# A change to a kernel

A Trainium2 kernel in raw Bass for eight cores. Each change is traced through the code before it is run; then its result is given, and at the end why.

## The inputs

The reference program's inputs, by name, type and shape, before any split over the cores:

~~~text
L0_attn_x: float32 [1, 2048, 128]
L0_attn_theta_log: float32 [64]
L0_attn_nu_log: float32 [64]
L0_attn_gamma_log: float32 [64]
L0_attn_B_re: float32 [64, 128]
L0_attn_B_im: float32 [64, 128]
L0_attn_C_re: float32 [128, 64]
L0_attn_C_im: float32 [128, 64]
L0_attn_D: float32 [128]
L0_ffn_W_qkv: float32 [128, 384]
L0_ffn_b_qkv: float32 [384]
L0_ffn_W_gate: float32 [128, 8]
L0_ffn_b_gate: float32 [8]
L0_ffn_W_experts: float32 [8, 128, 128]
L0_ffn_b_experts: float32 [8, 128]
L1_attn_w_qkv: float32 [128, 3072]
L1_attn_w_out: float32 [1024, 128]
L1_ffn_W1: float32 [128, 512]
L1_ffn_b1: float32 [512]
L1_ffn_W2: float32 [512, 128]
L1_ffn_b2: float32 [128]
~~~

## The kernel

This version passes the check below. Parts that the changes do not touch are left out, as marked.

~~~python
from contextlib import ExitStack
import numpy as np
import concourse.bass as bass
import concourse.mybir as mybir
FP32 = mybir.dt.float32
BF16 = mybir.dt.bfloat16
I32 = mybir.dt.int32
ALU = mybir.AluOpType
ACT = mybir.ActivationFunctionType
AX = mybir.AxisListType
NCORES = 8
P = 128
S, D = 2048, 128
HALF = 16
GLOB = 64
OWN = (S - GLOB) // NCORES
WIN = HALF + OWN
NQ = GLOB + WIN
REST = S - WIN
NCOL = S + GLOB
CH = 512
NC = S // CH
# ... lines 23 to 27 left out
NE = 8
H0, HD0 = 16, 8
NP0 = H0 // 2
# ... lines 31 to 35 left out
BLOCKS = 2
BG = GLOB // NCORES // BLOCKS
BQ = OWN // BLOCKS
# ... lines 39 to 41 left out
GQ = GLOB + HALF
assert BG + BQ == P
TILES = [slice(0, P)] + [slice(GQ + BQ * b - BG, GQ + BQ * (b + 1)) for b in range(BLOCKS)]
QT = len(TILES)
NQP = QT * P
NEG = -1.0e30
BIG = 3.0e38
# ... lines 49 to 60 stand in the diff
KPS = 2
SPP = NT // KPS
NSTEP = NP0 * SPP
UNITS = [(kc, t) for kc in range(NC) for t in range(5)]
NU = len(UNITS)
# ... lines 66 to 78 stand in the diff
    EXTRA.setdefault(_s, []).append(_job)
def lay_out_jobs():
    groups = []
    for p in range(1, NP0):
        for kc in range(NC):
# ... lines 84 to 90 stand in the diff
        jobs.append(("scan", 0, n))
        if n == TURN_LAG:
            jobs.append(("turn_left", 0, 0))
    def next_group():
# ... lines 95 to 117 stand in the diff
JOBS, PRE, BESIDE = lay_out_jobs()
FIRST_SCAN = [job[0] for job in JOBS].index("scan")
LAST_SCAN = max(j for j, job in enumerate(JOBS) if job[0] == "scan")
SCALAR_KINDS = ("u",)
# ... lines 122 to 125 left out
def drains(j):
    return sum(drained_by(i) == drained_by(j) for i in range(j + 1))
# ... lines 128 to 130 left out
def job_index(kind, p, at=0):
    return JOBS.index((kind, p, at))
def build(nc):
    def dram(name, shape, dt=FP32, kind="ExternalInput"):
        return nc.dram_tensor(name, shape, dt, kind=kind).ap()
# ... lines 136 to 147 left out
    be_in = dram("be_in", [NE, D])
    wqkv1_in = dram("wqkv1_in", [D, 3 * H1 * HD1])
    wout_in = dram("wout_in", [H1 * HD1, D])
    W1_in = dram("W1_in", [D, NI * P])
    b1_in = dram("b1_in", [P, NI])
    W2_in = dram("W2_in", [NI * P, D])
    b2_in = dram("b2_in", [D])
# ... lines 155 to 161 stand in the diff
            return ctx.enter_context(nc.sbuf_tensor(name, shape, dt))
        def sem(name):
            return ctx.enter_context(nc.semaphore(name))
        x_res = sb("x_res", [P, QT, D])
        ident = sb("ident", [P, P])
        xqT = sb("xqT", [P, NQ])
        gate_sb = sb("gate_sb", [P, QT, D])
# ... lines 169 to 189 left out
        kop = cut(NP0 * S // 2).bitcast(BF16).rearrange("p (a n) -> p a n", a=NP0)
# ... lines 191 to 205 left out
        xT = sb("xT", [P, NCOL])
        partsK = sb("partsK", [P, 3, S], BF16)
        partsQ = sb("partsQ", [P, 3, NQ], BF16)
        qleft = sb("qleft", [P, 3, H0, NLEFT], BF16)
        blocks = sb("blocks", [P, H0], BF16)
        qop = sb("qop", [P, NP0, NQ], BF16)
        qneg = sb("qneg", [P, LEFT], BF16)
        NPROBS, NPT = 4, 3
# ... lines 214 to 221 stand in the diff
        w_in = sb("w_in", [P, NCOL])
        state = w_in
        NSLOT = 5
        p1 = rot_x[:, 0:NSLOT * 2 * KW].rearrange("p (s g n) -> p s g n", s=NSLOT, g=2)
        st_cos = sb("st_cos", [P, NQ])
        st_sin = sb("st_sin", [P, NQ])
        outT0 = sb("outT0", [P, 2, NQ])
# ... lines 229 to 232 left out
        prm = sb("prm", [P, 3])
# ... lines 234 to 244 left out
        wg_sb = sb("wg_sb", [P, NE])
        bg_all = sb("bg_all", [P, NE])
        we_sb = sb("we_sb", [P, NE, D])
        be_sb = sb("be_sb", [NE + 1, D])
        logits = sb("logits", [P, QT, NE])
        gmax = sb("gmax", [P, QT])
        gsum = sb("gsum", [P, QT])
        gates = sb("gates", [P, QT, NE])
# ... lines 253 to 255 left out
        combT = sb("combT", [NE + 1, NQP])
# ... lines 257 to 264 left out
        left_rows = sb("left_rows", [2, P], BF16)
# ... lines 266 to 269 left out
        ps = ctx.enter_context(nc.psum_tensor("ps", [P, 8, CH], FP32))
# ... lines 271 to 273 left out
        def ring(j):
            return ps[:, ring_bank(j), :]
        SCAN_BANKS = 3
        def scan_bank(n):
            return ps[:, n % SCAN_BANKS, :]
        consts_made = sem("consts_made")
        ident_made = sem("ident_made")
        av_zeroed = sem("av_zeroed")
        vst_ones = sem("vst_ones")
        rows_zeroed = sem("rows_zeroed")
# ... lines 284 to 289 stand in the diff
        x_loaded = [sem(f"x_loaded{g}") for g in range(NC)]
        xres_loaded = sem("xres_loaded")
        prm_loaded = sem("prm_loaded")
        w0_loaded = sem("w0_loaded")
        gw_loaded = sem("gw_loaded")
# ... lines 295 to 307 left out
        filled = sem("filled")
        act_drained = sem("act_drained")
        dve_drained = sem("dve_drained")
        xq_made = sem("xq_made")
        hi_done = sem("hi_done")
        mid_done = sem("mid_done")
        lo_done = sem("lo_done")
        qleft_made = sem("qleft_made")
        q_stored = sem("q_stored")
        q_loaded = sem("q_loaded")
        ones_loaded = sem("ones_loaded")
        k_loaded = [sem(f"k_loaded{p}") for p in range(NP0)]
        k_half_loaded = sem("k_half_loaded")
        left_loaded = sem("left_loaded")
        gate_steps = sem("gate_steps")
        gate_max = sem("gate_max")
        gexp_in = sem("gexp_in")
        gexp_done = sem("gexp_done")
# ... lines 326 to 333 left out
        ring_filled = sem("ring_filled")
        ring_drained = sem("ring_drained")
        scan_filled = sem("scan_filled")
        scan_copied = sem("scan_copied")
# ... lines 338 to 344 left out
        gate0_steps = sem("gate0_steps")
        stats1_done = sem("stats1_done")
        std1_done = sem("std1_done")
        rstd1_done = sem("rstd1_done")
# ... lines 349 to 359 stand in the diff
            nth[kind, c] = (n, seen[eng], b)
        drained = {"act": act_drained, "dve": dve_drained}
        def bank(kind, c):
            return ps[:, nth[kind, c][2], :]
        def before(n):
            same = [m for m in range(n) if pre[m][2] == pre[n][2]]
            return pre[same[-1]] if same else None
        XG = [list(range(0, 5))] + [list(range(4 * g + 1, 4 * g + 5)) for g in range(1, NC)]
        LEVELS = S.bit_length() - 1
        EARLY = (NP0 - 1) * 2 * HD0
# ... lines 370 to 380 stand in the diff
        def part_of(m, a):
            return partsQ[:, a, :] if m == 0 else partsK[:, 2 - a, CH * (m - 1):CH * m]
        def flat(a):
            return a[:, :, :].rearrange("p t d -> p (t d)")
        def layer0_sync(sp):
            for g in range(NC):
                sp.dma_start(x_sb[:, 4 * g + 1:4 * g + 5, :],
                             x_in[CH * g:CH * (g + 1), :].rearrange("(t p) d -> p t d", p=P))\
                  .then_inc(x_loaded[g], 16)
                if g == 0:
# ... lines 391 to 425 stand in the diff
            sp.wait_ge(filled, nth["xT", NC - 1][0] + 1)
            sp.dma_start(decay, keep_in.rearrange("(a n) -> a n", a=1).broadcast_to([P, NCOL])).then_inc(keep_loaded, 16)
            sp.dma_start(we_sb[:, :, :], we_in.rearrange("e d f -> d e f")).then_inc(moe_loaded, 16)
            sp.dma_start(be_sb[0:NE, :], be_in).then_inc(moe_loaded, 16)
            sp.dma_start(be_sb[NE:NE + 1, :], bv_in).then_inc(moe_loaded, 16)
            sp.dma_start(x_res[0:GLOB, 0, :], x_in[S:NCOL, :]).then_inc(xres_loaded, 16)
            for t, tokens in enumerate(TILES):
                first = max(tokens.start, GLOB)
# ... lines 434 to 439 left out
            sp.dma_start(b2_all[:, :], b2_in.rearrange("(a n) -> a n", a=1).broadcast_to([P, D])).then_inc(l1_loaded, 16)
# ... lines 441 to 445 left out
        def layer0_gpsimd(pool):
            pool.memset(ones[:, :], 1.0).then_inc(consts_made, 1)
# ... lines 448 to 454 left out
            pool.affine_select(out=lower[:, :, :], in_=lower[:, :, :], compare_op=ALU.is_gt, fill=0.0,
                               base=0, pattern=[[1, NE], [-1, NE]], channel_multiplier=0).then_inc(consts_made, 1)
            pool.affine_select(out=blocks[:, :], in_=blocks[:, :], compare_op=ALU.is_ge, fill=0.0,
                               base=0, pattern=[[-HD0, H0]], channel_multiplier=1).then_inc(consts_made, 1)
# ... lines 459 to 539 left out
        def layer0_scalar(act):
# ... lines 541 to 563 left out
            def high(m):
                kind, c, n = ("q", 0, NQ) if m == 0 else ("k", m - 1, CH)
                act.wait_ge(filled, nth[kind, c][0] + 1)
                act.activation(part_of(m, 0), bank(kind, c)[:, 0:n], ACT.Identity,
                               bias=bqk_col[:, min(m, 1):min(m, 1) + 1]).then_inc(hi_done, 1)
            def middle(m):
                n = NQ if m == 0 else CH
                act.wait_ge(dve_drained, nth["q", 0][1] if m == 0 else nth["k", m - 1][1])
                act.activation(part_of(m, 1), rest[:, m % 3, 0:n], ACT.Copy).then_inc(mid_done, 1)
# ... lines 573 to 584 left out
            def drain_u(j):
                c = JOBS[j][1]
                n = GLOB if c < 0 else CH
                act.wait_ge(ring_filled, j + 1)
                act.activation(rot_x[:, cols_of(c)], ring(j)[:, 0:n], ACT.Identity, scale=eprm[:, 2:3])\
                   .then_inc(ring_copied, 1)
            def copy_rows(j):
                p = JOBS[j][1]
                act.wait_ge(ring_filled, j + 1)
                act.activation(qop[64:64 + SHIFT, p, 0:LEFT], ring(j)[64:64 + SHIFT, 0:LEFT], ACT.Copy)\
                   .then_inc(rows_copied, 1)
            def drain_v(c):
                drain("v", c, vst[:, TPC * c:TPC * (c + 1), :, 0:HD0],
                      bank("v", c).rearrange("p (t h d) -> p t h d", h=H0, d=HD0))
# ... lines 599 to 613 stand in the diff
                if n >= SCAN_RING:
                    act.wait_ge(ring_drained, drains(scans[n - SCAN_RING]))
# ... lines 616 to 626 stand in the diff
                if p >= 2:
                    act.wait_ge(ring_filled, job_index("out", p - 2) + 1)
                act.activation(outT0[:, p % 2, 0:NQ], av_ps, ACT.Copy).then_inc(out_drained, 1)
            for s in range(NSTEP):
                if 0 <= s - DECAY_AT < NC + 1:
                    act.wait_ge(keep_loaded, 16)
                    cols = cols_of(s - DECAY_AT if s - DECAY_AT < NC else -1)
                    act.activation(decay[:, cols], decay[:, cols], ACT.Identity, scale=r_col[:, 0:1]).then_inc(decay_done, 1)
                p, kk = s // SPP, s % SPP
                if kk == 1 and p > 0:
                    drain_out(p - 1)
                for e in (2 * s, 2 * s + 1):
                    act.wait_ge(scores_ready, e + 1)
# ... lines 640 to 652 stand in the diff
            act.wait_ge(z_sum, 3)
            act.activation(ez[:, :, EARLY:D], attn_sb[:, :, EARLY:D], ACT.Exp, scale=-1.0).then_inc(z_exp, 1)
            act.wait_ge(stats1_done, 2 * QT + 1)
            act.activation(std[:, 0:QT], var_eps[:, 0:QT], ACT.Sqrt).then_inc(std1_done, 1)
        def layer0_tensor(pe):
            def fill_pre(n):
                kind, c, b, eng = pre[n]
                prev = before(n)
                if prev:
                    pe.wait_ge(drained[prev[3]], nth[prev[0], prev[1]][1])
# ... lines 663 to 670 left out
                elif kind == "q":
                    pe.wait_ge(w0_loaded, 2 * 16)
                    pe.wait_ge(act_drained, nth["xT", 0][1])
                    pe.matmul(to[:, 0:GLOB], w0_sb[:, 0, :], xT[:, S:NCOL], start=True, stop=True)
                    mm = pe.matmul(to[:, GLOB:NQ], w0_sb[:, 0, :], xT[:, 0:WIN], start=True, stop=True)
                elif kind == "k":
                    pe.wait_ge(act_drained, nth["xT", c][1])
                    mm = pe.matmul(to, w0_sb[:, 1, :], xT[:, cols_of(c)], start=True, stop=True)
                elif kind == "logits":
                    pe.wait_ge(gw_loaded, 2 * 16)
                    pe.wait_ge(xq_made, 2)
# ... lines 682 to 684 left out
                elif kind == "v":
                    for t in range(TPC):
                        mm = pe.matmul(to[:, P * t:P * (t + 1)], xT[:, CH * c + P * t:CH * c + P * (t + 1)],
                                       w0_sb[:, 2, :], start=True, stop=True)
                else:
                    assert False
                mm.then_inc(filled, 1)
            def max_scores(to, p, kc, t, queries=None, start=True, stop=True):
                keys = slice(CH * kc, CH * (kc + 1))
# ... lines 694 to 704 stand in the diff
                last = same_bank_before(j)
                if last is None:
                    return
                if drained_by(last) == "act":
                    pe.wait_ge(ring_copied, drains(last))
                else:
# ... lines 711 to 719 stand in the diff
                    if at < 2:
                        pe.wait_ge(dve_drained, nth["k", 2 * at][1])
                    if at == 0:
                        pe.wait_ge(qleft_made, 3)
                    pe.wait_ge(lo_done, at + 2)
                    for r in range(NPROD):
# ... lines 726 to 750 stand in the diff
                    pe.wait_ge(ident_made, 1)
                    for a in range(3):
                        cols = slice(A0 + P * a, A0 + P * (a + 1)) if a < 2 else slice(0, GLOB)
                        for first in (True, False):
                            for g in range(2):
                                rows, t = (slice(0, P), 2 * a + g) if a < 2 else (slice(GLOB * g, GLOB * (g + 1)), 4)
                                left = neg_max[rows, p, t:t + 1].broadcast_to([rows.stop - rows.start, SHIFT]) if first \
# ... lines 758 to 760 left out
                elif kind == "turn_left":
                    pe.wait_ge(joined, 2)
                    pe.wait_ge(ident_made, 1)
                    pe.matmul(ring(j)[0:2, 0:P], neg_left[:, 0:1].broadcast_to([P, 2]), ident[:, :], start=True, stop=False)
                    mm = pe.matmul(ring(j)[0:2, 0:P], left_hi[:, :], ident_bf[:, :], start=False, stop=True)
                elif kind == "out":
                    pe.wait_ge(out_drained, p + 1)
                    for t in range(QT):
                        mm = pe.matmul(ring(j)[:, GLOB * t:GLOB * (t + 1)], outT0[:, p % 2, TILES[t]], fold[:, :],
                                       start=True, stop=True)
                elif kind == "u":
# ... lines 772 to 777 stand in the diff
                        mm = pe.transpose(ring(j)[0:NE, P * t:P * (t + 1)], gates[:, t, :], ident[:, :])
                elif kind == "bias":
                    pe.wait_ge(moe_loaded, 3 * 16)
                    pe.wait_ge(ring_drained, drains(job_index("combT", 0)))
                    for t in range(QT):
                        mm = pe.matmul(ring(j)[:, P * t:P * (t + 1)], combT[:, P * t:P * (t + 1)], be_sb[:, :],
# ... lines 784 to 794 left out
                mm.then_inc(ring_filled, 1)
            def scores_T(e):
                s, i = e // 2, e % 2
                p, kt = s // SPP, KPS * (s % SPP) + i
                if kt == 0:
                    pe.wait_ge(ring_drained, drains(job_index("turn", p)))
                    pe.wait_ge(rows_copied, p + 1)
# ... lines 802 to 808 stand in the diff
            def values(s):
                p, kk = s // SPP, s % SPP
                pe.wait_ge(probs_ready, 2 * s + 2)
# ... lines 812 to 816 left out
                        mm = pe.matmul(av_ps[32 * j:32 * j + SUM, :], vst[:, KPS * kk + i, 2 * p + g, :],
                                       probs[:, (2 * s + i) % NPROBS, g, :], start=(kk == 0), stop=(kk == SPP - 1))
                mm.then_inc(probs_used, 1)
# ... lines 820 to 826 stand in the diff
                fill_pre(n)
            for n, j in enumerate(lefts):
                fill_ring(j)
                if n < len(beside_left):
                    fill_pre(beside_left[n])
            for j in range(len(lefts), PRE):
                fill_ring(j)
# ... lines 834 to 841 stand in the diff
            pe.wait_ge(av_zeroed, 1)
            for s in range(NSTEP):
                beside = list(BESIDE[s])
                last = [j for j in beside if JOBS[j][0] == "turn"]
                beside = [j for j in beside if j not in last]
                first = sum(JOBS[j][0] != "max" for j in beside)
                if first < len(beside):
# ... lines 849 to 862 left out
        def layer0_vector(dve):
# ... lines 864 to 876 left out
            def normalise(g):
# ... lines 878 to 882 left out
                for t in tiles[:-1]:
                    dve.tensor_scalar(xn_sb[:, t, :], x_sb[:, t, :], mv[:, t, 0:1], rstd[:, t:t + 1],
                                      ALU.subtract, ALU.mult).then_inc(xn_done, 1)
            def reduce_theta():
                dve.wait_ge(prm_done, 2)
                th = eprm[:, 0:1]
                dve.tensor_scalar(ang_i[:, :], th, 1.0 / (TWO_PI_HI + TWO_PI_LO), None, ALU.mult).then_inc(angle_steps, 1)
# ... lines 890 to 892 left out
                dve.scalar_tensor_tensor(out=ang[:, 1:2], in0=ang[:, 0:1], scalar=-TWO_PI_HI, in1=th,
                                         op0=ALU.mult, op1=ALU.add).then_inc(angle_steps, 1)
                dve.wait_ge(angle_steps, 3)
                dve.scalar_tensor_tensor(out=ang[:, 6:7], in0=ang[:, 0:1], scalar=-TWO_PI_LO, in1=ang[:, 1:2],
                                         op0=ALU.mult, op1=ALU.add).then_inc(angle_steps, 1)
            def halve_angle():
                dve.wait_ge(angle_steps, 4)
                dve.tensor_scalar(ang[:, 2:3], ang[:, 6:7], 0.5, None, ALU.mult).then_inc(angle_steps, 1)
                dve.wait_ge(angle_steps, 5)
                dve.scalar_tensor_tensor(out=ang[:, 7:8], in0=ang[:, 2:3], scalar=-1.0, in1=ang[:, 2:3],
                                         op0=ALU.mult, op1=ALU.max).then_inc(angle_steps, 1)
                dve.wait_ge(angle_steps, 6)
                dve.tensor_scalar(ang[:, 3:4], ang[:, 7:8], -1.0, PI_2, ALU.mult, ALU.add).then_inc(angle_steps, 1)
                dve.tensor_scalar(ang[HID:P, 2:3], ang[HID:P, 2:3], -1.0, None, ALU.mult).then_inc(angle_steps, 1)
            def remainder(m):
                kind, c, n = ("q", 0, NQ) if m == 0 else ("k", m - 1, CH)
                dve.wait_ge(hi_done, m + 1)
                if m >= 3:
                    dve.wait_ge(lo_done, m - 2)
                dve.scalar_tensor_tensor(out=rest[:, m % 3, 0:n], in0=bank(kind, c)[:, 0:n],
                                         scalar=bqk_col[:, min(m, 1):min(m, 1) + 1], in1=part_of(m, 0),
                                         op0=ALU.add, op1=ALU.subtract).then_inc(dve_drained, 1)
# ... lines 915 to 922 stand in the diff
            moments(1)
            normalise(0)
            moments(2)
# ... lines 926 to 932 left out
            dve.wait_ge(lo_done, 1)
            for a in range(3):
                dve.tensor_tensor(qleft[:, a, :, :], partsQ[:, a, LEFT:NQ].unsqueeze(1).broadcast_to([P, H0, NLEFT]),
                                  blocks[:, :].unsqueeze(2).broadcast_to([P, H0, NLEFT]), ALU.mult).then_inc(qleft_made, 1)
# ... lines 937 to 951 stand in the diff
                dve.wait_ge(ring_filled, j + 1)
                dve.tensor_reduce(to, ring(j), AX.X, ALU.max).then_inc(ring_drained, 1)
            drain_max(0)
# ... lines 955 to 960 left out
            def choose_experts():
                dve.wait_ge(gexp_done, 1)
                gstep(dve.tensor_reduce(gsum[:, :], gates[:, :, :], AX.X, ALU.add))
                gstep(dve.reciprocal(gmax[:, :], gsum[:, :]))
                gstep(dve.tensor_tensor(gates[:, :, :], gates[:, :, :], gmax[:, :].unsqueeze(2).broadcast_to([P, QT, NE]),
                                        ALU.mult))
                mine = gates[:, :, :].unsqueeze(3).broadcast_to([P, QT, NE, NE])
                other = gates[:, :, :].unsqueeze(2).broadcast_to([P, QT, NE, NE])
                gstep(dve.tensor_tensor(beats[:, :, :, :], other, mine, ALU.is_gt))
                gstep(dve.tensor_tensor(ties[:, :, :, :], other, mine, ALU.is_equal))
                dve.wait_ge(consts_made, 6)
                gstep(dve.tensor_tensor(ties[:, :, :, :].rearrange("p t e j -> p t (e j)"),
                                        ties[:, :, :, :].rearrange("p t e j -> p t (e j)"),
                                        lower[:, :, :].rearrange("p e j -> p (e j)").unsqueeze(1).broadcast_to([P, QT, NE * NE]),
                                        ALU.mult))
                gstep(dve.tensor_tensor(beats[:, :, :, :], beats[:, :, :, :], ties[:, :, :, :], ALU.add))
                gstep(dve.tensor_reduce(logits[:, :, :], beats[:, :, :, :], AX.X, ALU.add))
                dve.scalar_tensor_tensor(out=gates[:, :, :], in0=logits[:, :, :], scalar=2.0, in1=gates[:, :, :],
                                         op0=ALU.is_lt, op1=ALU.mult).then_inc(comb_done, 1)
            def join_left():
                dve.wait_ge(hi_zeroed, 2)
                dve.tensor_reduce(neg_left[:, 0:1], left_max[:, :], AX.X, ALU.max, negate=True).then_inc(joined, 1)
                dve.tensor_reduce(left_hi[:, 1:2], left_max[:, :], AX.X, ALU.max).then_inc(joined, 1)
            def join(p):
                found = scan_max[:, :] if p == 0 else tile_max[:, p, :]
                found = found.rearrange("p (k t) -> p t k", t=5)
                dve.tensor_reduce(neg_max[:, p, :], found, AX.X, ALU.max, negate=True).then_inc(joined, 1)
                dve.tensor_reduce(max_hi[:, p, :, 1], found, AX.X, ALU.max).then_inc(joined, 1)
            def z_part(cols, n):
                z = attn_sb[:, :, cols]
                dve.tensor_tensor(z, z, gate_sb[:, :, cols], ALU.add).then_inc(z_sum, 1)
                dve.wait_ge(z_sum, 2 * n + 1)
                dve.tensor_tensor(y_sb[:, :, cols], y_sb[:, :, cols], z, ALU.mult).then_inc(z_sum, 1)
            def x1_part(cols, n):
# ... lines 995 to 997 left out
                dve.tensor_scalar(e, e, 1.0, None, ALU.add).then_inc(gate0_steps, 1)
# ... lines 999 to 1001 left out
                dve.tensor_tensor(e, e, y_sb[:, :, cols], ALU.mult).then_inc(gate0_steps, 1)
                dve.wait_ge(gate0_steps, 4 * n + 3)
                dve.tensor_tensor(x_res[:, :, cols], x_res[:, :, cols], e, ALU.add).then_inc(gate0_steps, 1)
            def scan():
                dve.wait_ge(decay_done, NC + 1)
                dve.wait_ge(rot_done, 3 * len(SEGS))
                for n, (cols, phases) in enumerate(SEGS):
                    if n == 1:
                        dve.wait_ge(scan_done, 1)
# ... lines 1011 to 1029 stand in the diff
                    if kind == "max" and UNITS[at] == (NC - 1, 3):
                        dve.wait_ge(ring_drained, drains(j))
                        join(p)
                        if p == NP0 - 1:
                            scan()
                elif kind == "scan":
                    dve.wait_ge(scan_copied, at + 1)
                    dve.tensor_tensor_reduce(
                        scan_out[:, at % SCAN_RING, :], ring(j), scan_in[:, at % SCAN_RING, :], 1.0, -BIG,
                        ALU.add, ALU.max, scan_max[:, at:at + 1]).then_inc(ring_drained, 1)
                    if at == NSCAN - 1:
                        dve.wait_ge(ring_drained, drains(j))
                        join(0)
# ... lines 1043 to 1050 stand in the diff
                    dve.wait_ge(consts_made, 9)
                    dve.tensor_copy(combT[0:NE, :], ring(j)[0:NE, 0:NQP]).then_inc(ring_drained, 1)
                elif kind == "bias":
                    dve.tensor_copy(flat(gate_sb), ring(j)[:, 0:NQP]).then_inc(ring_drained, 1)
                    dve.wait_ge(ring_drained, drains(j))
                elif kind == "moe":
# ... lines 1057 to 1065 left out
                    dve.sem_inc(ring_drained, 1)
                elif kind == "y":
                    dve.tensor_copy(y_sb[:, p, :], ring(j)[:, 0:D]).then_inc(ring_drained, 1)
                    dve.wait_ge(ring_drained, drains(j))
                else:
                    if p == NP0 - 1:
                        dve.wait_ge(sum_steps, NE * QT)
# ... lines 1073 to 1075 left out
                    dve.wait_ge(ring_filled, j + 1)
                    sums = ring(j)[:, 0:QT * GLOB].rearrange("p (t g d) -> p t g d", g=2, d=32)
                    rden = rden0[:, :].rearrange("p (t g) -> p t g", g=2)
                    dve.reciprocal(rden, sums[:, :, :, HD0]).then_inc(out_rden, 1)
# ... lines 1080 to 1135 left out
        for n, (kind, c, eng) in enumerate(pre1):
# ... lines 1137 to 1172 left out
        def layer1_tensor(pe):
            def fill1(n):
# ... lines 1175 to 1200 left out
                elif kind == "v":
                    part, half = c // 2, c % 2
# ... lines 1203 to 1215 left out
            def scores(n):
# ... lines 1217 to 1222 left out
                for to, frm in (((0, KW), 0),) if b == 0 else ((((0, GLOB), 0), ((GLOB, KW), NQ - KB))):
                    for g in range(2):
                        rows = slice(HD1 * g, HD1 * (g + 1))
# ... lines 1226 to 1228 left out
            def turn(n):
# ... lines 1230 to 1397 left out
        with nc.Block() as block:
            @block.sync
            def _(sp):
# ... lines 1401 to 1403 left out
            def _(pool):
# ... lines 1405 to 1407 left out
            def _(act):
# ... lines 1409 to 1411 left out
            def _(pe):
# ... lines 1413 to 1415 left out
            def _(dve):
# ... lines 1417 to 1429 left out
        blocks.append(np.concatenate([globals_, np.concatenate([np.zeros((BQ, GLOB)), window], axis=1)]))
# ... lines 1431 to 1470 left out
    for core in range(NCORES):
# ... lines 1472 to 1479 left out
~~~

## The check

Each version is built for the chip and then run in the instruction-level simulator with its race detector on. The run must end, and the outputs must be finite and agree with the reference within bounds. A version can fail by a data race, a semaphore race, a deadlock, NaN or inf, wrong values, a read of memory that it has not written, or a refusal by the build. The simulator fills memory that was never written with NaN and refuses most reads of bytes that still belong to an earlier tile.

## Change 1, to the kernel above

~~~diff
--- before.py
+++ after.py
@@ -49,12 +49,13 @@
 TWO_PI_HI = 6.28125
 TWO_PI_LO = 0.0019353071795864769
 PI_2 = 1.5707963267948966
-Q_PART = [0, 0, 1, 1, 0, 2]
-K_PART = [2, 1, 1, 0, 0, 0]
+Q_PART = [0, 0, 1, 0, 1, 2]
+K_PART = [0, 1, 0, 2, 1, 0]
 NPROD = len(Q_PART)
-KR = NPROD * HD0
 SHIFT = 2
-KX = SHIFT + KR
+STRIDE = SHIFT + NPROD
+HALF_ROWS = STRIDE * HD0
+assert HALF_ROWS == 64
 A0, A1, LEFT = GLOB, GLOB + P, GLOB + 2 * P
 NLEFT = NQ - LEFT
 assert NLEFT * H0 == P
@@ -66,13 +67,14 @@
 SCANS = [(half, t) for half in range(NC // 2) for t in range(5)]
 NSCAN = len(SCANS)
 SCAN_RING = 4
-TURN_LAG = 2
+TURN_LAG = 3
 GROUPS_PER_KC = 3
 BEFORE_TURN, LEAD = 1, 2
-GAIN = 1
+GAIN = 2
+TURN_AFTER = 2
 EXTRA = {SPP * (p + 1) + 2: [("out", p, 0)] for p in range(NP0 - 1)}
 for _s, _job in [(2, ("u", -1, 0)), (3, ("u", 0, 0)), (4, ("u", 1, 0)), (5, ("u", 2, 0)), (6, ("u", 3, 0)),
-                 (44, ("combT", 0, 0)), (46, ("bias", 0, 0)),
+                 (40, ("logits", 0, 0)), (49, ("combT", 0, 0)), (51, ("bias", 0, 0)),
                  (NSTEP - 9, ("moe", 0, 0)), (NSTEP - 8, ("moe", 0, 1)), (NSTEP - 7, ("moe", 1, 0)), (NSTEP - 5, ("moe", 1, 1)),
                  (NSTEP - 4, ("moe", 2, 0)), (NSTEP - 4, ("moe", 2, 1)),
                  (NSTEP - 3, ("y", 0, 0)), (NSTEP - 2, ("y", 1, 0)), (NSTEP - 1, ("y", 2, 0))]:
@@ -84,7 +86,7 @@
             duo0, duo1, both = ([("max", p, 5 * kc + t) for t in ts] for ts in ((0, 1), (2, 3), (4,)))
             groups += [duo0, both, duo1]
     per_pair = GROUPS_PER_KC * NC
-    at, jobs, turns = 0, [], []
+    at, jobs = 0, []
     for kc in range(NC):
         jobs.append(("left", 0, kc))
     for n in range(NSCAN):
@@ -95,23 +97,23 @@
         nonlocal at
         jobs.extend(groups[at])
         at += 1
-        if turns:
-            jobs.append(("turn", turns.pop(0), 0))
-        if at % per_pair == 0:
-            turns.append(at // per_pair)
+        if at % per_pair == TURN_AFTER and at > per_pair:
+            jobs.append(("turn", at // per_pair, 0))
     for n in range(LEAD):
         if n == BEFORE_TURN:
             jobs.append(("turn", 0, 0))
         next_group()
-    pre, beside = len(jobs), []
+    pre, beside, last_group = len(jobs), [], 0
     for s in range(NSTEP):
         begin = len(jobs)
         jobs.extend(EXTRA.get(s, []))
         goal = LEAD + per_pair * (s + 1) // SPP + min(GAIN, s // 2)
         while at < min(goal, len(groups)):
             next_group()
-        if at == len(groups) and turns:
-            jobs.append(("turn", turns.pop(0), 0))
+        if at == len(groups) and ("turn", NP0 - 1, 0) not in jobs and s > last_group:
+            jobs.append(("turn", NP0 - 1, 0))
+        if at < len(groups):
+            last_group = s + 1
         beside.append(range(begin, len(jobs)))
     jobs.append(("out", NP0 - 1, 0))
     return jobs, pre, beside
@@ -155,7 +157,7 @@
     mask_in = dram("mask_in", [BLOCKS, P, KW])
     pick_in = dram("pick_in", [P, BLOCKS * BG])
     out = dram("out", [BLOCKS, P, D], kind="ExternalOutput")
-    q_heads = dram("q_heads", [H0, KR, NQ], BF16, kind="Internal")
+    q_heads = dram("q_heads", [3, 2 * HD0, NP0, NQ], BF16, kind="Internal")
     ctx = ExitStack()
     with ctx:
         def sb(name, shape, dt=FP32):
@@ -214,8 +216,9 @@
         probs = sb("probs", [P, NPROBS, 2, NQ])
         rest = probs[:, :, :, :].rearrange("p s g n -> p s (g n)")[:, :, 0:CH]
         scan_in = rest[:, 0:SCAN_RING, :]
-        ones = sb("ones", [SHIFT, CH], BF16)
+        ones = sb("ones", [2 * HD0, CH], BF16)
         ident_bf = sb("ident_bf", [P, P], BF16)
+        warm_col = sb("warm_col", [P, 1])
         cos_t = sb("cos_t", [P, S])
         sin_t = sb("sin_t", [P, S])
         rot_x = sb("rot_x", [P, NCOL])
@@ -284,6 +287,9 @@
         qop_zeroed = sem("qop_zeroed")
         hi_zeroed = sem("hi_zeroed")
         qneg_made = sem("qneg_made")
+        q0_loaded = sem("q0_loaded")
+        warmed = sem("warmed")
+        exp_warm = sem("exp_warm")
         joined = sem("joined")
         rows_copied = sem("rows_copied")
         ring_copied = sem("ring_copied")
@@ -349,11 +355,11 @@
         xn1_done = sem("xn1_done")
         pre = [("xT", -1, 0, "act"), ("xT", 0, 1, "act"), ("q", 0, 4, "dve"), ("xT", 1, 2, "act"),
                ("k", 0, 5, "dve"), ("xT", 2, 3, "act"), ("k", 1, 6, "dve"), ("xT", 3, 0, "act"), ("k", 2, 7, "dve"),
-               ("k", 3, 4, "dve"), ("logits", 0, 1, "dve"), ("v", 0, 2, "act"), ("v", 1, 3, "act")]
+               ("k", 3, 4, "dve"), ("v", 0, 3, "act")]
         FIRST_BESIDE = len(pre)
-        kinds = [("v", 2, 4), ("v", 3, 3)]
+        kinds = [("v", 1, 3), ("v", 2, 3), ("v", 3, 3)]
         pre += [(k, c, b, "act") for k, c, b in kinds]
-        beside_scan = {2 * n + 1: FIRST_BESIDE + n for n in range(len(kinds))}
+        beside_scan = {3 * n + 1: FIRST_BESIDE + n for n in range(len(kinds))}
         nth, seen = {}, {"act": 0, "dve": 0}
         for n, (kind, c, b, eng) in enumerate(pre):
             seen[eng] += 1
@@ -370,11 +376,16 @@
         def cols_of(c):
             return slice(S, NCOL) if c < 0 else slice(CH * c, CH * (c + 1))
         SEGS = [(slice(WIN, S), slice(0, REST)), (slice(0, WIN), slice(REST, S)), (slice(S, NCOL), slice(0, GLOB))]
-        RUN = 2 * HD0
-        assert K_PART == [2, 1, 1, 0, 0, 0]
+        PAIR = 2 * HD0
+        def rows_of(n):
+            return slice(n, n + STRIDE * (PAIR - 1) + 1, STRIDE)
         NEAR = 6
-        DECAY_AT = 30
-        BUSY = [24, 10, 12, 49]
+        DECAY_AT = 32
+        GEXP_AT = 42
+        GATES_AT = 44
+        LEFT_AT = 6
+        BUSY = [24, 0, 12, 49]
+        WARM = 2
         def keep_busy(pe, n, b):
             for _ in range(n):
                 pe.transpose(ps[:, b, 0:P], ident[:, :], ident[:, :])
@@ -391,35 +402,33 @@
                     sp.wait_ge(rows_zeroed, 1)
                     sp.dma_start(x_sb[0:GLOB, 0, :], x_in[S:NCOL, :]).then_inc(x_loaded[0], 16)
             sp.wait_ge(consts_made, 1)
-            for g in range(2):
-                sp.dma_start(kop[64 * g:64 * g + SHIFT, :, :].rearrange("p a (r n) -> p (a r) n", n=CH),
-                             ones[:, :].unsqueeze(1).broadcast_to([SHIFT, NP0 * NC, CH])).then_inc(ones_loaded, 16)
+            for n in range(SHIFT):
+                sp.dma_start(kop[rows_of(n), :, :].rearrange("p a (r n) -> p (a r) n", n=CH),
+                             ones[:, :].unsqueeze(1).broadcast_to([PAIR, NP0 * NC, CH])).then_inc(ones_loaded, 16)
+            sp.wait_ge(qop_zeroed, 1)
             for part, ready in ((0, hi_done), (1, mid_done), (2, lo_done)):
                 sp.wait_ge(ready, 1)
                 for r in range(NPROD):
                     if Q_PART[r] == part:
-                        rows = q_heads[:, RUN * (r // 2):RUN * (r // 2 + 1), :].rearrange("h (d i) n -> i h d n", i=2)
-                        sp.dma_start(rows[r % 2], partsQ[:, part, :]).then_inc(q_stored, 16)
-            def load_k(p, cols, loaded):
-                for g in range(2):
-                    heads, row = slice(HD0 * (2 * p + g), HD0 * (2 * p + g + 1)), 64 * g + SHIFT
-                    for slot in range(2):
-                        sp.dma_start(kop[row + RUN * slot:row + RUN * (slot + 1), p, cols],
-                                     partsK[heads, slot:slot + 2, cols]).then_inc(loaded, 16)
-                    sp.dma_start(kop[row + 2 * RUN:row + KR, p, cols],
-                                 partsK[heads, 2, cols].unsqueeze(1).broadcast_to([HD0, 2, cols.stop - cols.start]))\
-                      .then_inc(loaded, 16)
-            sp.wait_ge(lo_done, 1 + NC // 2)
-            load_k(0, slice(0, S // 2), k_loaded[0])
-            sp.wait_ge(lo_done, 1 + NC)
-            load_k(0, slice(S // 2, S), k_half_loaded)
+                        sp.dma_start(qop[rows_of(SHIFT + r), 0, :], partsQ[0:PAIR, part, :]).then_inc(q0_loaded, 16)
+            def load_k(p, cols, part, loaded):
+                for r in range(NPROD):
+                    if K_PART[r] == part:
+                        sp.dma_start(kop[rows_of(SHIFT + r), p, cols], partsK[PAIR * p:PAIR * (p + 1), 2 - part, cols])\
+                          .then_inc(loaded, 16)
+            for half, loaded in ((0, k_loaded[0]), (1, k_half_loaded)):
+                for part, ready in ((0, hi_done), (1, mid_done), (2, lo_done)):
+                    sp.wait_ge(ready, 1 + NC // 2 * (half + 1))
+                    load_k(0, slice(S // 2 * half, S // 2 * (half + 1)), part, loaded)
             for p in range(1, 3):
-                load_k(p, slice(0, S), k_loaded[p])
+                for part in range(3):
+                    load_k(p, slice(0, S), part, k_loaded[p])
             sp.dma_start(BT[:, :], BT_in).then_inc(rec_loaded, 16)
             sp.dma_start(CT[:, :, :], CT_in.rearrange("a k m -> k a m")).then_inc(rec_loaded, 16)
             sp.dma_start(D_col[:, :], D_in).then_inc(rec_loaded, 16)
             for p in range(3, NP0):
-                load_k(p, slice(0, S), k_loaded[p])
+                for part in range(3):
+                    load_k(p, slice(0, S), part, k_loaded[p])
             sp.wait_ge(ring_copied, drains(job_index("u", NC - 1)))
             for g in range(2):
                 sp.dma_start(w_in[HID * g:HID * (g + 1), :], rot_x[HID * (1 - g):HID * (2 - g), :]).then_inc(swapped, 16)
@@ -599,15 +608,11 @@
             high(NC)
             middle(NC - 1)
             middle(NC)
-            act.wait_ge(q_stored, NPROD * 16)
-            for g in range(2):
-                act.dma_start(qop[64 * g + SHIFT:64 * g + KX, :, :], q_heads.rearrange("(p g) r n -> g r p n", g=2)[g])\
-                   .then_inc(q_loaded, 16)
-            act.wait_ge(gexp_in, 1)
-            act.activation(gates[:, :, :], logits[:, :, :], ACT.Exp).then_inc(gexp_done, 1)
+            for part in range(3):
+                act.wait_ge(lo_done, 1)
+                act.dma_start(q_heads[part].rearrange("e p n -> p e n"), partsQ[:, part, :]).then_inc(q_stored, 16)
             act.wait_ge(vst_ones, 1)
             drain_v(0)
-            drain_v(1)
             scans = [j for j, job in enumerate(JOBS) if job[0] == "scan"]
             for n in range(NSCAN):
                 act.wait_ge(scan_filled, n + 1)
@@ -616,11 +621,17 @@
                 act.activation(scan_in[:, n % SCAN_RING, :], scan_bank(n), ACT.Relu).then_inc(scan_copied, 1)
                 if n in beside_scan:
                     drain_v(pre[beside_scan[n]][1])
-            act.wait_ge(ring_drained, drains(job_index("turn_left", 0)))
-            for g in range(2):
-                act.dma_start(qop[64 * g:64 * g + SHIFT, :, LEFT:NQ],
-                              left_rows[:, :].rearrange("a (b g n) -> a b g n", g=2, n=NLEFT)[:, :, g, :])\
-                   .then_inc(left_loaded, 16)
+                if n == 0:
+                    act.wait_ge(q_stored, 3 * 16)
+                if n < NPROD:
+                    act.dma_start(qop[rows_of(SHIFT + n), 1:NP0, :], q_heads[Q_PART[n], :, 1:NP0, :]).then_inc(q_loaded, 16)
+                if n == LEFT_AT:
+                    act.wait_ge(ring_drained, drains(job_index("turn_left", 0)))
+                    for g in range(2):
+                        act.dma_start(qop[64 * g:64 * g + SHIFT, :, LEFT:NQ],
+                                      left_rows[:, :].rearrange("a (b g n) -> a b g n", g=2, n=NLEFT)[:, :, g, :])\
+                           .then_inc(left_loaded, 16)
+            act.activation(warm_col[:, :], prm[:, 0:1], ACT.Exp).then_inc(exp_warm, 1)
             copy_rows(job_index("turn", 0))
             def drain_out(p):
                 act.wait_ge(probs_used, SPP * (p + 1))
@@ -640,13 +651,12 @@
                     if s >= 2:
                         act.wait_ge(probs_used, s - 1)
                     act.activation(probs[:, e % NPROBS, :, :], exp_ps[e % 2], ACT.Exp, scale=SC0).then_inc(probs_ready, 1)
-                    if e % 2 == 0:
-                        for j in BESIDE[s - 1] if s > 0 else ():
-                            if JOBS[j][0] == "turn":
-                                copy_rows(j)
-                        for j in BESIDE[s]:
-                            if JOBS[j][0] == "u":
-                                drain_u(j)
+                    for j in BESIDE[s]:
+                        if JOBS[j][0] == ("u", "turn")[e % 2]:
+                            (drain_u, copy_rows)[e % 2](j)
+                if s == GEXP_AT:
+                    act.wait_ge(gexp_in, 1)
+                    act.activation(gates[:, :, :], logits[:, :, :], ACT.Exp).then_inc(gexp_done, 1)
             drain_out(NP0 - 1)
             act.wait_ge(z_sum, 1)
             act.activation(ez[:, :, 0:EARLY], attn_sb[:, :, 0:EARLY], ACT.Exp, scale=-1.0).then_inc(z_exp, 1)
@@ -694,11 +704,11 @@
                 queries = qop[:, p, :] if queries is None else queries
                 if t == 4:
                     for g in range(2):
-                        rows = slice(64 * g, 64 * g + KX)
+                        rows = slice(64 * g, 64 * (g + 1))
                         mm = pe.matmul(to[GLOB * g:GLOB * (g + 1), :], queries[rows, 0:GLOB], kop[rows, p, keys],
                                        start=start, stop=stop)
                 else:
-                    first, rows = (A0, A1)[t // 2], slice(64 * (t % 2), 64 * (t % 2) + KX)
+                    first, rows = (A0, A1)[t // 2], slice(64 * (t % 2), 64 * (t % 2 + 1))
                     mm = pe.matmul(to, queries[rows, first:first + P], kop[rows, p, keys], start=start, stop=stop)
                 return mm
             def ring_free(j):
@@ -711,9 +721,14 @@
                     pe.wait_ge(ring_drained, drains(last))
                 if JOBS[last][0] == "turn":
                     pe.wait_ge(rows_copied, JOBS[last][1] + 1)
+            def keep_warm(n):
+                for _ in range(n):
+                    mm = pe.matmul(ps[:, 4, :], ident_bf[:, :], partsK[:, 2, 0:CH], start=True, stop=True)
+                return mm
             def fill_ring(j):
                 kind, p, at = JOBS[j]
-                ring_free(j)
+                if kind != "scan":
+                    ring_free(j)
                 if j + 1 < len(JOBS) and kind == "max" and UNITS[at][1] in (0, 2):
                     ring_free(j + 1)
                 if kind == "left":
@@ -726,25 +741,34 @@
                         mm = pe.matmul(ring(j), qleft[:, Q_PART[r], :, :].rearrange("p h n -> p (h n)"),
                                        partsK[:, 2 - K_PART[r], CH * at:CH * (at + 1)], start=(r == 0), stop=(r == NPROD - 1))
                 elif kind == "scan":
+                    half, t = SCANS[at]
+                    if t in (1, 3):
+                        return
+                    both = (at, at + 1) if t < 4 else (at,)
                     if at == 0:
-                        pe.wait_ge(k_loaded[p], 16 * 2 * 3)
-                        pe.wait_ge(q_loaded, 2 * 16)
+                        pe.wait_ge(k_loaded[p], 16 * NPROD)
+                        pe.wait_ge(q0_loaded, NPROD * 16)
                         pe.wait_ge(ones_loaded, 2 * 16)
-                        pe.wait_ge(qop_zeroed, 2)
-                        pe.wait_ge(qneg_made, 2)
-                        pe.wait_ge(act_drained, nth["v", 0][1])
-                        pe.wait_ge(dve_drained, nth["logits", 0][1])
+                        pe.wait_ge(qneg_made, 1)
+                        pe.wait_ge(ident_made, 1)
+                        pe.wait_ge(act_drained, nth["xT", NC - 1][1])
                     if at == NSCAN // 2:
-                        pe.wait_ge(k_half_loaded, 16 * 2 * 3)
-                    half, t = SCANS[at]
-                    if at >= SCAN_BANKS:
-                        pe.wait_ge(scan_copied, at - SCAN_BANKS + 1)
-                    mm = max_scores(ring(j), p, 2 * half, t)
-                    max_scores(scan_bank(at), p, 2 * half + 1, t, stop=False)
-                    max_scores(scan_bank(at), p, 2 * half, t, qneg[:, :], start=False).then_inc(scan_filled, 1)
+                        pe.wait_ge(k_half_loaded, 16 * NPROD)
+                    for n in both:
+                        ring_free(j + n - at)
+                        if n >= SCAN_BANKS:
+                            pe.wait_ge(scan_copied, n - SCAN_BANKS + 1)
+                    for n in both:
+                        max_scores(ring(j + n - at), p, 2 * half, t + n - at).then_inc(ring_filled, 1)
+                    for n in both:
+                        max_scores(scan_bank(n), p, 2 * half + 1, t + n - at, stop=False)
+                    for n in both:
+                        max_scores(scan_bank(n), p, 2 * half, t + n - at, qneg[:, :], start=False).then_inc(scan_filled, 1)
+                    keep_warm(WARM)
+                    return
                 elif kind == "max":
                     if at == 0:
-                        pe.wait_ge(k_loaded[p], 16 * 2 * 3)
+                        pe.wait_ge(k_loaded[p], 16 * NPROD)
                     mm = max_scores(ring(j), p, *UNITS[at])
                 elif kind == "turn":
                     pe.wait_ge(joined, 2 * (p + 2))
@@ -772,6 +796,11 @@
                     if p < 0:
                         pe.wait_ge(rec_loaded, 3 * 16)
                     mm = pe.matmul(ring(j)[:, 0:GLOB if p < 0 else CH], BT[:, :], xT[:, cols_of(p)], start=True, stop=True)
+                elif kind == "logits":
+                    pe.wait_ge(gw_loaded, 2 * 16)
+                    pe.wait_ge(xq_made, 2)
+                    for t in range(QT):
+                        mm = pe.matmul(ring(j)[:, NE * t:NE * (t + 1)], xqT[:, TILES[t]], wg_sb[:, :], start=True, stop=True)
                 elif kind == "combT":
                     pe.wait_ge(comb_done, 1)
                     for t in range(QT):
@@ -802,7 +831,7 @@
                 if e >= 2:
                     pe.wait_ge(probs_ready, e - 1)
                 for g in range(2):
-                    rows = slice(64 * g, 64 * g + KX)
+                    rows = slice(64 * g, 64 * (g + 1))
                     mm = pe.matmul(exp_ps[e % 2][:, g, :], kop[rows, p, P * kt:P * (kt + 1)], qop[rows, p, :],
                                    start=True, stop=True)
                 mm.then_inc(scores_ready, 1)
@@ -820,7 +849,7 @@
             pe.wait_ge(consts_made, 5)
             keep_busy(pe, BUSY[0], 7)
             lefts = [j for j in range(PRE) if JOBS[j][0] == "left"]
-            beside_left = range(FIRST_BESIDE - 3, FIRST_BESIDE)
+            beside_left = range(FIRST_BESIDE - 1, FIRST_BESIDE)
             for n in range(beside_left.start):
                 if pre[n][0] == "q":
                     keep_busy(pe, BUSY[1], 7)
@@ -834,8 +863,7 @@
                 if JOBS[j][0] == "scan" and JOBS[j][2] in beside_scan:
                     fill_pre(beside_scan[JOBS[j][2]])
                 if j == LAST_SCAN:
-                    pe.wait_ge(scan_copied, NSCAN - 2)
-                    keep_busy(pe, BUSY[2], (NSCAN - 3) % SCAN_BANKS)
+                    keep_warm(BUSY[2]).then_inc(warmed, 1)
             pe.wait_ge(act_drained, seen["act"])
             pe.wait_ge(scan_copied, NSCAN)
             pe.wait_ge(left_loaded, 2 * 16)
@@ -915,8 +943,7 @@
             dve.memset(x_sb[GLOB:P, 0, :], 0.0).then_inc(rows_zeroed, 1)
             dve.memset(max_hi[:, :, :, :], 0.0).then_inc(hi_zeroed, 1)
             dve.memset(left_hi[:, :], 0.0).then_inc(hi_zeroed, 1)
-            for g in range(2):
-                dve.memset(qop[64 * g:64 * g + SHIFT, :, 0:LEFT], 0.0).then_inc(qop_zeroed, 1)
+            dve.memset(qop[:, :, :], 0.0).then_inc(qop_zeroed, 1)
             reduce_theta()
             halve_angle()
             moments(0)
@@ -937,15 +964,9 @@
             remainder(2)
             remainder(3)
             remainder(4)
-            dve.wait_ge(filled, nth["logits", 0][0] + 1)
-            dve.wait_ge(gw_loaded, 2 * 16)
-            dve.tensor_tensor(logits[:, :, :], bank("logits", 0)[:, 0:QT * NE].rearrange("p (t e) -> p t e", e=NE),
-                              bg_all[:, :].unsqueeze(1).broadcast_to([P, QT, NE]), ALU.add).then_inc(dve_drained, 1)
-            dve.wait_ge(dve_drained, nth["logits", 0][1])
-            dve.tensor_reduce(gmax[:, :], logits[:, :, :], AX.X, ALU.max).then_inc(gate_max, 1)
-            dve.wait_ge(gate_max, 1)
-            dve.tensor_tensor(logits[:, :, :], logits[:, :, :], gmax[:, :].unsqueeze(2).broadcast_to([P, QT, NE]),
-                              ALU.subtract).then_inc(gexp_in, 1)
+            dve.wait_ge(qop_zeroed, 1)
+            dve.wait_ge(q0_loaded, NPROD * 16)
+            dve.tensor_scalar(qneg[:, :], qop[:, 0, 0:LEFT], -1.0, None, ALU.mult).then_inc(qneg_made, 1)
             def drain_max(j):
                 kind, p, at = JOBS[j]
                 to = left_max[:, at:at + 1] if kind == "left" else tile_max[:, p, at:at + 1]
@@ -1011,19 +1032,14 @@
                     dve.tensor_tensor_scan(state[:, cols], decay[:, cols], rot_x[:, cols],
                                            state[:, S - 1:S] if n == 1 else 0.0, ALU.mult, ALU.add).then_inc(scan_done, 1)
             for j, (kind, p, at) in enumerate(JOBS):
+                if j == BESIDE[GATES_AT][0]:
+                    choose_experts()
                 if j == 0 or drained_by(j) == "act":
                     continue
-                if kind in ("scan", "turn", "turn_left", "y", "combT", "bias", "moe"):
+                if kind in ("scan", "turn", "turn_left", "y", "logits", "combT", "bias", "moe"):
                     dve.wait_ge(ring_filled, j + 1)
                 if kind in ("left", "max"):
                     drain_max(j)
-                    if kind == "left" and at == 1:
-                        dve.wait_ge(q_loaded, 2 * 16)
-                        for g in range(2):
-                            rows = slice(64 * g, 64 * g + KX)
-                            dve.wait_ge(qop_zeroed, 2)
-                            dve.tensor_scalar(qneg[rows, :], qop[rows, 0, 0:LEFT], -1.0, None, ALU.mult).then_inc(qneg_made, 1)
-                        choose_experts()
                     if kind == "left" and at == NC - 1:
                         dve.wait_ge(ring_drained, drains(j))
                         join_left()
@@ -1043,8 +1059,17 @@
                 elif kind == "turn":
                     dve.tensor_copy(qop[0:SHIFT, p, 0:LEFT], ring(j)[0:SHIFT, 0:LEFT]).then_inc(ring_drained, 1)
                     if p == 0:
-                        dve.wait_ge(act_drained, seen["act"])
+                        dve.wait_ge(warmed, 1)
                         dve.memset(av_ps, 0.0).then_inc(av_zeroed, 1)
+                elif kind == "logits":
+                    dve.wait_ge(gw_loaded, 2 * 16)
+                    dve.tensor_tensor(logits[:, :, :], ring(j)[:, 0:QT * NE].rearrange("p (t e) -> p t e", e=NE),
+                                      bg_all[:, :].unsqueeze(1).broadcast_to([P, QT, NE]), ALU.add).then_inc(ring_drained, 1)
+                    dve.wait_ge(ring_drained, drains(j))
+                    dve.tensor_reduce(gmax[:, :], logits[:, :, :], AX.X, ALU.max).then_inc(gate_max, 1)
+                    dve.wait_ge(gate_max, 1)
+                    dve.tensor_tensor(logits[:, :, :], logits[:, :, :], gmax[:, :].unsqueeze(2).broadcast_to([P, QT, NE]),
+                                      ALU.subtract).then_inc(gexp_in, 1)
                 elif kind == "turn_left":
                     dve.tensor_copy(left_rows[:, :], ring(j)[0:2, 0:P]).then_inc(ring_drained, 1)
                 elif kind == "combT":
~~~

### Trace

1. The hunks in order.
- Constants: `Q_PART`, `K_PART`, `STRIDE`=8, `HALF_ROWS`=64; lag, gain, `TURN_AFTER`, and `EXTRA` gains a `logits` job.
- `lay_out_jobs`: where turns are placed.
- `q_heads`: shape [3,16,8,328]. `ones` becomes [16,512]; `warm_col` is new.
- Semaphores `q0_loaded`, `warmed`, `exp_warm` are new.
- `pre`: `logits` leaves it; `v` banks become 3,3,3,3; `beside_scan` becomes {1,4,7}.
- `rows_of`, `GEXP_AT`, `GATES_AT`, `LEFT_AT`, `WARM`, `BUSY`.
- Sync: strided loads of `kop`, and of `qop` for pair 0.
- Scalar: `q_heads` stores, `qop` loads for pairs 1 to 7 inside the scan loop, left rows at n=6, `copy_rows` placement, gate exponential.
- Tensor: 64-row operands, `keep_warm` on bank 4, scans filled two at a time, `logits` as a ring job, `warmed`.
- Vector: one whole `qop` memset, earlier `qneg`, gates moved, `av_ps` memset behind `warmed`.

2. Does the new row layout still give the same product? `rows_of(n)` is n, n+8, ..., n+120, 16 rows. Element e=8g+d lands on row 64g+8d+n, so head g has rows 64g to 64g+63. The pairs (0,0),(0,1),(1,0),(0,2),(1,1),(2,0) are the same set as before. `kop` holds ones on rows 0 and 1 modulo 8. The memset leaves `qop` zero there, except rows 64g and 64g+1, which carry the shift. Rows 8, 9, 16 and so on add zero times one. The contraction is correct.

3. Shapes of the DMAs. NP0*NC=32, so the ones load is [16,32,512] on both sides. The store `q_heads[part].rearrange("e p n -> p e n")` is [8,16,328] against `partsQ[:, part, :]` with row 16p+e; it matches in order. The load `q_heads[Q_PART[n], :, 1:NP0, :]` is [16,7,328], as is `qop[rows_of(SHIFT + n), 1:NP0, :]`. The step of 8 partitions sits in dim 0 of a DMA; the Trainium skill's DMA page warns about later dims that step partitions, and none does here.

4. K counts. Parts 0, 1, 2 of `K_PART` occur 3, 2 and 1 times, six DMAs per `load_k` set. `k_loaded[p]` and `k_half_loaded` end at 96 and PE waits `16 * NPROD`=96. Half 0 waits for 3 on `hi_done`, `mid_done`, `lo_done`; half 1 waits for 5. Closed.

5. Pair 0 of `qop`. SP waits `qop_zeroed` 1 and then issues six loads onto `q0_loaded`. PE waits 96 at scan 0, and DVE waits 96 before `qneg`. PE also waits `qneg_made` 1. Closed for pair 0.

6. Do the scalar queue's loads of `qop` pairs 1 to 7 follow the memset? They are issued after `act.wait_ge(scan_filled, n + 1)` with n=0. That increment follows PE's wait on `q0_loaded`, whose DMAs follow `qop_zeroed`. The DRAM read follows `act.wait_ge(q_stored, 3 * 16)`. Write side closed.

7. Who waits for those loads to land? They are issued at n=0 to 5 with `.then_inc(q_loaded, 16)`, a final value of 96. The diff removes `pe.wait_ge(q_loaded, 2 * 16)` from the scan branch and `dve.wait_ge(q_loaded, 2 * 16)` from the vector loop. The printed new code has no wait on `q_loaded` in place of them. The first reader is job ("max",1,0), laid out by `next_group` with `LEAD`=2, thus inside `PRE`. PE reaches it in `for j in range(len(lefts), PRE): fill_ring(j)`. Its whole branch is `if at == 0: pe.wait_ge(k_loaded[p], 16 * NPROD)` followed by `max_scores`, which reads `qop[0:64, 1, 64:192]`.

8. Can another semaphore carry the order?
- `k_loaded[1]` counts SP's loads of `kop` only.
- `ring_free` waits `ring_drained`, `ring_copied` or `rows_copied`. These show that DVE or ACT progressed, so at most that ACT issued the DMAs.
- `scan_copied` likewise proves issue.
- `left_loaded` belongs to a different DMA on the same queue and is awaited only after the `PRE` loop. The Trainium skill's DMA page says completion is not FIFO per issuing engine: the semaphore of a later DMA on fewer engines says nothing about an earlier DMA's other engines. These DMAs have 2 partitions against 16 for the loads, so it would not help even if awaited earlier.
- The turn between the two lead groups waits `joined`, `rows_copied` and ring semaphores, none fed by `q_loaded`.
- `fill_pre` for `v` 1 to 3 waits on drains; its lines before the `q` branch are left out, but they also run for the first entries, before any of these loads is issued, so a wait there could not be met.

The write of `qop[rows 2..7 mod 8, 1, :]` and PE's read of it are therefore unordered. Later, `scores_T(e)` for p=1 reads the same bytes with only `ring_drained` and `rows_copied` in the printed lines.

9. Does something refuse or hang earlier? Step count: SPP=8, NSTEP=64, 84 groups. `BESIDE[44]`: the goal rises from 2+66+2=70 to 2+67+2=71, so the range is not empty and `[0]` exists. Turn 1 is appended when at=14, at s=6 (goal 2+10+2=14), before step 8 needs it. Group 84 is reached at s=53; `last_group` is 53, so turn 7 goes to s=54, ahead of step 56. Closed.

10. Paired scans. Pairs are (0,1),(2,3),4,(5,6),(7,8),9; each job gets its own `ring_filled` increment and the t=1,3 visits return. `turn_left` follows scan 3 in `JOBS`, so pair (2,3) stays adjacent. For n=6 PE waits `scan_copied` 4, meaning scans 0 to 3, all filled. `drain_v` follows n=1,4,7, where PE fills v 1,2,3 on bank 3 after the previous drain. No cycle there.

11. `LEFT_AT`=6: ACT waits the drain of `turn_left`, filled after pair (2,3), so it is reachable. Its write, columns 320 to 327, misses PE's 0 to 319.

12. `keep_warm` writes bank 4. Its former reader, the `k` 3 drain, comes before `lo_done` 5, which PE awaited in the lefts. The `av_ps` memset waits `warmed`. `ring_bank` is left out, so no more is claimed there.

13. Gates: `logits` in step 40, exponential after step 42, `choose_experts` before the first job of step 44, `combT` in step 49. DVE sets `gexp_in` in job order before it waits `gexp_done`. Closed.

14. Weighing: layout, counts and schedule hold up. The lost wait on `q_loaded` is present on every schedule: the DMA write of `qop` pairs 1 to 7 and PE's first `max` read of pair 1 have no chain between them. The bytes were zeroed by the memset, so the read would not be of unwritten memory. The race detector is expected to report the `qop` access, and no printed line makes a build refusal or hang come before it.

Verdict before the run: it fails with a data race (chance of passing: 6 in 100).

### Result

The version failed with a data race.

~~~text
RaceCondition: Single-core race (core 0)
READ(qop) without proper synchronization with prior op WRITE(qop) that updates q_loaded to 16, but this READ only waited on q_loaded >= 0. The prior op is SDMA packets on HWDGE queue of Activation (qActDynamicHW) engines 0,1,2,3,4,5,6,7,8,9,10,11,12,13,14,15 (#8 on engine 0).
Prior Instruction I-482 : ACT DMACopy wait:S[q_stored]>=48 out=[dt.bfloat16@qop_set+5576:[[20992, 16], [1, 2296]]] in=[dt.bfloat16@q_heads_set+328:[[2624, 16], [1, 2296]]] queue=qActDynamicHW mode=Copy oob_is_err=True cce_op=AluOpType.bypass single_packet=False ant_dge_precooked=False  update:S[q_loaded]+=16
Current Instruction I-1302 :  PE Matmult wait:S[k_loaded1]>=96 out=[dt.float32@ps_set+3072:[[4096, 128], [1, 512]]] in=[dt.bfloat16@arena_set+2048:[[30720, 64], [1, 512]], dt.bfloat16@qop_set+392:[[2624, 64], [1, 128]]] start_tensor_calc=True stop_tensor_calc=True tile_size=(64, 128) tile_position=(0, 0)  update:S[ring_filled]++1
~~~

## Trying a fix

Steps 7 and 8 found it: I-482 is a `q_loaded` DMA into `qop` pairs 1 to 7, and I-1302 is job ("max",1,0), waiting only `k_loaded1` 96. PE must await all six loads, 96, at that first reader; its later reads then follow.

~~~diff
--- before.py
+++ after.py
@@ -769,4 +769,5 @@
                 elif kind == "max":
                     if at == 0:
+                        pe.wait_ge(q_loaded, NPROD * 16)
                         pe.wait_ge(k_loaded[p], 16 * NPROD)
                     mm = max_scores(ring(j), p, *UNITS[at])
~~~

The six loads end `q_loaded` at 96, so the wait covers all of them before the first `max` read and, by PE's order, before `scores_T` of pair 1. ACT issues the last load after `scan_filled` 6, and PE fills every scan before any `max` job, so no cycle arises. The main risk is a second race behind this one, such as the moved gates or `keep_warm` on bank 4 against left-out aliases. Chance of passing: 80 in 100.

The patched version passed the check.

The run confirms that one wait for all six loads orders them before the reads of pairs 1 to 7, and that it causes no deadlock; the patched version was not run on a chip. The patch cures the fault. PE meets the wait again for each later pair, where the count is already reached, so no part of the change is given up. The moved gates and bank 4 brought no complaint, but no run tested those hunks alone.

## Why change 1 failed

The deciding rule is on the Trainium skill's DMA page: only the full completion count shows that the data has landed. Without it a chip could multiply zeros from the memset, or half-landed rows, and get wrong maxima (not run). In the passing kernel `pe.wait_ge(q_loaded, 2 * 16)` before scan 0 protected these reads; its replacement there, `q0_loaded`, covers pair 0 only.

The trace in hindsight. Steps 7 and 8 decided it: they named the removed waits, the loads, the job ("max",1,0) and the exact slice `qop[0:64, 1, 64:192]`. Recounted: 96 for `q_loaded`; groups 84; goal 71 at s=44; turn 1 at s=6; turn 7 at s=54; these numbers hold. Two statements of step 8 are false. It says that `scores_T` has only the `ring_drained` and `rows_copied` waits in the printed lines, but the diff also shows `pe.wait_ge(probs_ready, e - 1)` for e of 2 and more. That wait shows only that ACT has finished an earlier exponential, so it does not order the loads and the verdict stands. Step 8 is also wrong to list `rows_copied` among the waits of the turn between the two lead groups: that is turn 0, no earlier turn holds its bank, and `rows_copied` first rises only after turn 0 is filled. The first reader, ("max",1,0), comes before that turn in any case. Step 8's remark on `fill_pre` rested partly on left-out lines, and step 12 left `ring_bank` open. The patched version differs by one wait and passes, so layout, counts, paired scans, bank 4 use and gate placement raise no complaint in the simulator. That says nothing about the chip.

To carry over. When a load is split over two semaphores, list every reader of the part on the second one, and find a wait for its full count that is ordered before each such read, either on the reading engine or on another engine that the reader waits for.
